# A change to a kernel

A Trainium2 kernel in raw Bass. Each change is traced through the code before it is run; then its result is given, and at the end why.

## The inputs

From the reference program:

~~~python
kernel_name = 'mk_cond_resid_d4_seqx_r4_8c1319'
~~~

The reference program's inputs, by name, type and shape:

~~~text
x: float32 [4, 512, 512]
fside_BxSx1_0: float32 [4, 512, 1]
cond_2048: float32 [4, 512]
L1_cond_W_emb: float32 [512, 1024]
L1_cond_b_emb: float32 [1024]
L1_cond_g_norm: float32 [512]
L1_cond_W_qkv: float32 [512, 1536]
L1_cond_g_q: float32 [32]
L1_cond_g_k: float32 [32]
L1_cond_W_out: float32 [512, 512]
L2_cond_W_ih: float32 [512, 1536]
L2_cond_W_hh: float32 [512, 1536]
L2_cond_b_ih: float32 [1536]
L2_cond_b_hh: float32 [1536]
L3_cond_ada_w: float32 [512, 3072]
L3_cond_ada_b: float32 [3072]
L3_cond_qkv_w: float32 [512, 6144]
L3_cond_qkv_b: float32 [6144]
L3_cond_out_w: float32 [2048, 512]
L3_cond_out_b: float32 [512]
L3_cond_ffn_w1: float32 [512, 2048]
L3_cond_ffn_b1: float32 [2048]
L3_cond_ffn_w2: float32 [2048, 512]
L3_cond_ffn_b2: float32 [512]
~~~

## The kernel

This version passes the check below. Parts that the changes do not touch are left out, as marked.

~~~python
from contextlib import ExitStack
import concourse.bass as bass
from concourse import mybir
F32 = mybir.dt.float32
F16 = mybir.dt.float16
I32 = mybir.dt.int32
I16 = mybir.dt.int16
U16 = mybir.dt.uint16
ALU = mybir.AluOpType
ACT = mybir.ActivationFunctionType
AX = mybir.AxisListType
P = 128
B, T, D = 4, 512, 512
TT = T // P
NT = B * TT
KD = D // P
# ... lines 17 to 22 left out
class Mem:
# ... lines 24 to 26 left out
    def sb(self, name, shape, dt=F32):
        return self.ctx.enter_context(self.nc.sbuf_tensor(self.phase + name, shape, dt))
    def ps(self, name, shape, dt=F32):
        return self.ctx.enter_context(self.nc.psum_tensor(self.phase + name, shape, dt))
# ... lines 31 to 38 left out
def at(i, n=1):
    return bass.ds(i, n)
class SplitBeside:
# ... lines 42 to 44 left out
        for src, hi, lo, scale in jobs:
# ... lines 46 to 59 left out
    def scalar(self, act):
        for j, (_, hi, _, scale) in enumerate(self.pieces):
            act.wait_ge(self.loaded[j % self.SLOTS], 16 * (j // self.SLOTS + 1))
            act.activation(hi, self.slot(j), ACT.Copy, scale=scale)
            act.activation(self.slot(j), self.slot(j), ACT.Copy, scale=scale).then_inc(self.scaled, 1)
    def pool(self, pool):
        for j, (_, hi, lo, _) in enumerate(self.pieces):
            pool.wait_ge(self.scaled, j + 1)
            pool.tensor_tensor(lo, self.slot(j), hi, ALU.subtract).then_inc(self.lo_done, 1)
def topk_phase(nc, X, const, x_in, side, cond, jobs):
    E = T * D // P
    with ExitStack() as ctx:
# ... lines 72 to 96 left out
        before = m.sb("before", [P, NT])
# ... lines 98 to 121 left out
        def _(sp):
            sp.dma_start(X[:], x_in.rearrange("b (t p) d -> p (b t) d", p=P)).then_inc(x_loaded, 16)
# ... lines 124 to 127 left out
        def _(act):
            act.preload_act_table(ACT.Exp)
            act.wait_ge(max_ready, 1)
            with act.Fori(0, NT) as n:
                act.activation(adj[:, at(n), :], X[:, at(n), :], ACT.Exp, bias=nmax[:, at(n)],
                               accum_out=rsum[:, at(n)]).then_inc(exp_done, 1)
            split.scalar(act)
        @block.gpsimd
        def _(pool):
            pool.wait_ge(adj_done, NT)
# ... lines 138 to 144 left out
        def _(pe):
# ... lines 146 to 176 left out
            pe.wait_ge(ties_counted, NT)
# ... lines 178 to 183 left out
        def _(dve):
# ... lines 185 to 195 left out
            dve.tensor_reduce(nmax[:], X[:], AX.X, ALU.max, negate=True).then_inc(max_ready, 1)
            dve.wait_ge(exp_done, NT)
# ... lines 198 to 214 left out
            for half, src in enumerate((hi, lo)):
# ... lines 216 to 223 left out
                def decide(g, k):
# ... lines 225 to 227 left out
                    dve.tensor_scalar(low[:, p], cand[:, p], after, None, ALU.subtract).then_inc(low_ready[g], 1)
# ... lines 229 to 232 left out
                    dve.scalar_tensor_tensor(out=cand[:, p], in0=ge[:, p], scalar=gain, in1=low[:, p],
                                             op0=ALU.mult, op1=ALU.add).then_inc(cand_ready[g], 1)
# ... lines 235 to 274 left out
            with dve.Fori(0, B) as b:
                for t in range(TT):
                    n = b * TT + t
                    dve.tensor_scalar(eq[:, at(n), :], adj[:, at(n), :], thrf[:, at(b)], None,
                                      ALU.is_equal, ALU.add, accum_out=ties[:, at(n)]).then_inc(ties_counted, 1)
# ... lines 280 to 282 left out
            with dve.Fori(0, B) as b:
                for t in range(TT):
# ... lines 285 to 287 left out
                    flat = lambda v: v.rearrange("p o d -> p (o d)")
                    xs, es = flat(X[:, at(n), :]), flat(eq[:, at(n), :])
                    dve.tensor_tensor_scan(r, es, zeros[:], before[:, at(n)], ALU.add, ALU.add).then_inc(dv, 1)
# ... lines 291 to 296 left out
                    dve.tensor_tensor(xs, xs, r, ALU.add).then_inc(dv, 1)
            n_dv[0] += 3 * NT
XS = 8.0
WS = 32.0
UNSCALE = 1.0 / (XS * WS)
def flat(v):
    return v.rearrange("p o d -> p (o d)")
def products(pe, out, left, right, start, stop):
    (lh, ll), (rh, rl) = left, right
    pe.matmul(out, lh, rh, start=start, stop=False)
    pe.matmul(out, lh, rl, start=False, stop=False)
    return pe.matmul(out, ll, rh, start=False, stop=stop)
def split_weights(nc, name, jobs):
    WIDE = 2048
    pieces = []
    for src, hi, lo, scale in jobs:
# ... lines 313 to 318 left out
    with ExitStack() as ctx:
# ... lines 320 to 331 left out
        def _(act):
            for j, (_, hi, _, w, scale) in enumerate(pieces):
                act.wait_ge(loaded[j % SLOTS], 16 * (j // SLOTS + 1))
                act.activation(hi, stage[:, j % SLOTS, 0:w], ACT.Copy, scale=scale).then_inc(hi_done, 1)
        @block.vector
        def _(dve):
            for j, (_, hi, lo, w, scale) in enumerate(pieces):
                dve.wait_ge(hi_done, j + 1)
                dve.scalar_tensor_tensor(out=lo, in0=stage[:, j % SLOTS, 0:w], scalar=scale, in1=hi, op0=ALU.mult,
                                         op1=ALU.subtract).then_inc(lo_done, 1)
class Heads:
    CREDIT = 2
    def __init__(self, m, S, PT, O, ident, scores, values, out, scale, lag=2):
        self.S, self.PT, self.O, self.ident = S, PT, O, ident
        self.scores, self.values, self.out, self.scale = scores, values, out, scale
# ... lines 347 to 367 left out
    def pe_scores(self, pe, h, t, u):
        pe.wait_ge(self.exp_done, u + 1)
        self.scores(pe, self.S[t % 2], h, t).then_inc(self.scores_ready, 1)
# ... lines 371 to 409 left out
    def dve_copy(self, dve, t, u):
        dve.wait_ge(self.exp_done, u + 1 + self.CREDIT)
        dve.reciprocal(self.rinv[:, t:t + 1], self.rsum[:, t:t + 1]).then_inc(self.rinv_ready, 1)
        dve.wait_ge(self.copied_a, u + 1 + self.CREDIT)
        slot = self.turned[:, t % self.slots]
        dve.tensor_tensor(slot[:, 1].rearrange("p s q -> p (s q)"), self.PT[t % 2],
                          slot[:, 0].rearrange("p s q -> p (s q)"), ALU.subtract).then_inc(self.copied_v, 1)
    def dve_out(self, dve, h, t, u):
        dve.wait_ge(self.pv_ready, u + 1 + self.slots)
        dve.wait_ge(self.rinv_ready, u + 1)
        dve.tensor_scalar(self.out(h, t), self.O[t % 2], self.rinv[:, t:t + 1], None, ALU.mult)\
           .then_inc(self.out_copied, 1)
    def run(self, eng, heads, first_unit, current, turn, done, beside=None, turn_lag=1, done_lag=None, tail=1,
# ... lines 423 to 435 left out
        self.parity, self.nth = 0, (1, 2)
        head(0, True, heads - 1)
        with eng.Fori(0, (heads - 1 - tail) // 2) as pair:
            for self.parity in (1, 0):
                self.nth = (pair + 2, pair + (3 - self.parity))
                head(pair * 2 + (2 - self.parity), False, heads)
        for h in range(heads - tail, heads):
            self.parity, self.nth = h % 2, ((h + 1) // 2 + 1, (h + 2) // 2 + 1)
            head(h, False, heads - 1 - h)
        end = first_unit + heads * TT
        for more in range(self.lag):
            for stage, lag in stages:
                if more < lag:
                    stage(heads - 1, TT + more - lag, end + more - lag)
class GroupedHeads(Heads):
    GROUP = 4
    def __init__(self, m, S, PT, O, ident, scores, values, out):
        super().__init__(m, S, PT, None, ident, scores, values, out, 1.0, lag=3)
        self.O = O
# ... lines 455 to 463 left out
    def pe_values(self, pe, h, t, u, groups):
# ... lines 465 to 468 left out
        bank, j = self.place(h, t)
        for s in range(TT):
            v = self.values(h, s)
            w = v[0].shape[-1]
            mm = products(pe, self.O[bank][:, j * w:(j + 1) * w], (slot[:, 0, s, :], slot[:, 1, s, :]), v,
# ... lines 474 to 483 left out
    def dve_copy(self, dve, t, u):
        dve.wait_ge(self.copied_a, u + 1 + self.CREDIT)
        slot = self.turned[:, t % self.slots]
        dve.tensor_tensor(slot[:, 1].rearrange("p s q -> p (s q)"), self.PT[t % 2],
                          slot[:, 0].rearrange("p s q -> p (s q)"), ALU.subtract).then_inc(self.copied_v, 1)
    def dve_out(self, dve, h, t, u, groups):
# ... lines 490 to 493 left out
        dve.reciprocal(self.rinv[:, half, :], self.rsum[:, half, :]).then_inc(self.rinv_ready, 1)
# ... lines 495 to 498 left out
        dve.tensor_tensor(o, self.O[half].rearrange("p (j d) -> p j d", j=n),
# ... lines 500 to 512 left out
def small_attention_phase(nc, X, const, a, W, Wo, store):
    H, DH = 16, 32
    EPS = 1e-6
    w_qkv, w_out = W, Wo
    with ExitStack() as ctx:
# ... lines 518 to 524 left out
        mod = m.sb("mod", [P, 2 * KD, B])
        ss = m.sb("ss", [P, NT])
        rstd = m.sb("rstd", [P, NT])
        tmp = m.sb("tmp", [P, 2, D])
        xn = m.sb("xn", [P, TT, D])
        y32 = m.sb("y32", [P, KD, T])
        yh, yl = m.sb("yh", [P, KD, T], F16), m.sb("yl", [P, KD, T], F16)
        raw = m.sb("raw", [P, TT, 2, D])
        w_emb = raw[:].rearrange("p t a d -> p t (a d)")
        vh, vl = m.sb("vh", [P, TT, D], F16), m.sb("vl", [P, TT, D], F16)
# ... lines 535 to 546 stand in the diff
        sq_done = m.sem("sq_done")
        ms_ready = m.sem("ms_ready")
        root_done = m.sem("root_done")
        rstd_ready = m.sem("rstd_ready")
        gg_ready = m.sem("gg_ready")
        xn_ready = m.sem("xn_ready")
# ... lines 553 to 555 left out
        yl_ready = m.sem("yl_ready")
        qkv_ready = m.sem("qkv_ready")
# ... lines 558 to 567 left out
        q_copied = m.sem("q_copied")
        k_copied = m.sem("k_copied")
        o_turned = m.sem("o_turned")
        oh_ready = m.sem("oh_ready")
        ol_ready = m.sem("ol_ready")
        y_out = m.sem("y_out")
        y_added = m.sem("y_added")
        x_added = m.sem("x_added")
        bank_free = m.sem("bank_free")
        vl_ready = m.sem("vl_ready")
# ... lines 578 to 588 stand in the diff
            sp.dma_start(c_T[:], a["cond_columns"]).then_inc(cond_loaded, 16)
            sp.dma_start(w_emb, a["L1_cond_W_emb"].rearrange("(k p) n -> p k n", p=P)).then_inc(cond_loaded, 16)
            sp.dma_start(b_emb[:], a["b_emb_columns"]).then_inc(cond_loaded, 16)
            sp.dma_start(g_norm[:], a["g_norm_columns"]).then_inc(cond_loaded, 16)
            for j, g in enumerate(("L1_cond_g_q", "L1_cond_g_k")):
                sp.dma_start(g_qk[:, j, :], a[g].rearrange("(o d) -> o d", o=1).broadcast_to([P, DH]))\
# ... lines 595 to 597 left out
        def _(pool):
            hs.credits(pool)
            pool.sem_inc(xT_ready, 1)
            pool.wait_ge(rstd_ready, 1)
            def norm_rows(b):
                pool.wait_ge(xT_ready, b * KD + 1)
                for t in range(TT):
                    n = b * TT + t
# ... lines 606 to 614 stand in the diff
                if b + 1 < B:
                    norm_rows(b + 1)
                store.pool(pool, b)
        @block.tensor
        def _(pe):
            pe.wait_ge(cond_loaded, 96)
            for f in range(2 * KD):
                for k in range(KD):
                    mm = pe.matmul(bank[0][:, f * B:(f + 1) * B], w_emb[:, k, f * P:(f + 1) * P], c_T[:, k, :],
# ... lines 624 to 650 stand in the diff
                    pe.wait_ge(k_copied, b * H + h + 1)
                    for i, src in enumerate((q4, k4)):
                        for t in range(TT):
                            mm = pe.transpose(q_bank[i][:, t * P:(t + 1) * P],
                                              src[:, t, h, :, :].rearrange("p f d -> p (f d)"),
                                              const["ident16"][:])
                    mm.then_inc(qk_turned, 1)
                pe.wait_ge(vl_ready, (b + 1) * TT + 1)
                pe.wait_ge(lo4_done, (b + 1) * TT * 2)
                turn_qk(0)
                def current(h, t, u):
                    if t == 0:
                        pe.wait_ge(q_copied, b * H + h + 2)
                        pe.wait_ge(k_copied, b * H + h + 2)
# ... lines 665 to 668 left out
                hs.run(H, hs_first, current, lambda h, t, u: hs.pe_turn(pe, t, u),
                       lambda h, t, u: hs.pe_values(pe, h, t, u, b * GROUPS), beside)
                for k in range(KD):
                    pe.wait_ge(hs.group_out, b * GROUPS + k + 3)
                    for t in range(TT):
# ... lines 674 to 679 stand in the diff
                    for k in range(KD):
                        mm = products(pe, qkv_bank[t % 2][:],
# ... lines 682 to 699 stand in the diff
                def high_parts(t):
                    for j, dst in enumerate((q4, k4)):
                        act.wait_ge(q_gained, b * TT * 2 + t * 2 + j + 1)
                        src = raw[:, t, j, :].rearrange("p (h d) -> p h d", h=H)
                        for e in range(2):
# ... lines 705 to 724 stand in the diff
                        copy_q(h + 1)
                hs.run(H, b * (H * TT), lambda h, t, u: hs.act_exp(act, h, t, u, b * GROUPS),
                       lambda h, t, u: hs.act_copy(act, t, u), lambda h, t, u: None, beside)
# ... lines 728 to 743 stand in the diff
                                  1.0 if f < KD else 0.0, ALU.add, ALU.add)
            dve.engine_nop().then_inc(mod_ready, 1)
            dve.wait_ge(mod_ready, 1)
            for f in range(KD):
                dve.tensor_scalar(mod[:, f, :], mod[:, f, :], g_norm[:, f:f + 1], XS, ALU.mult, ALU.mult)
            dve.tensor_scalar(mod[:, KD:2 * KD, :], mod[:, KD:2 * KD, :], XS, None, ALU.mult).then_inc(mod_ready, 1)
            dve.wait_ge(mod_ready, 2)
            dve.engine_nop().then_inc(mod_ready, 1)
            dve.sem_inc(bank_free, 2)
            dve.sem_inc(y_added, 2)
            dve.sem_inc(q_copied, 1)
# ... lines 755 to 772 stand in the diff
                    dve.wait_ge(ssq_ready, b * TT + t + 2)
                    dve.tensor_scalar(ssq[:, t, :], ssq[:, t, :], 1.0 / DH, EPS, ALU.mult, ALU.add)\
                       .then_inc(hms_ready, 1)
                    dve.wait_ge(hroot_done, b * TT + t + 1)
                    dve.reciprocal(rq[:, t, :], rq[:, t, :]).then_inc(rq_ready, 1)
                    dve.wait_ge(rq_ready, b * TT + t + 1)
                    for j in range(2):
                        v = raw[:, t, j, :].rearrange("p (h d) -> p h d", h=H)
                        r = rq[:, t, j * H:(j + 1) * H].rearrange("p (h o) -> p h o", o=1).broadcast_to([P, H, DH])
                        if j == 0:
                            dve.tensor_tensor(v, v, r, ALU.mult).then_inc(normed, 1)
                            dve.wait_ge(normed, b * TT + t + 1)
# ... lines 785 to 790 stand in the diff
                        for e in range(2):
# ... lines 792 to 800 stand in the diff
                        copy_k(h + 1)
                hs.run(H, b * (H * TT), lambda h, t, u: hs.dve_max(dve, t, u),
                       lambda h, t, u: hs.dve_copy(dve, t, u),
                       lambda h, t, u: hs.dve_out(dve, h, t, u, b * GROUPS), beside, turn_lag=2, done_lag=4)
# ... lines 805 to 819 stand in the diff
GIS = 64.0
def gate_input_phase(nc, X, const, a, w_ih, gi):
    G = 3 * KD
    with ExitStack() as ctx:
        m = Mem(nc, ctx, "gatein_")
# ... lines 825 to 827 left out
        xh, xl = m.sb("gi_xh", [P, KD, T], F16), m.sb("gi_xl", [P, KD, T], F16)
        bank = [m.ps(f"gbank{i}", [P, D]) for i in range(8)]
# ... lines 830 to 832 left out
        full = m.sb("gi_full", [P, 2, T])
# ... lines 834 to 836 left out
        out_bank = bank[4:8]
        gi_rz, gi_n = gi
        part_of = lambda g, e, b: gi_rz[:, :, g // KD, g % KD, e, at(b)].rearrange("p t o -> p (t o)")
        n_of = lambda g, b: gi_n[:, :, g - 2 * KD, at(b)].rearrange("p t o -> p (t o)")
# ... lines 841 to 845 left out
        def _(pool):
            with pool.Fori(0, B) as b:
                for t in range(TT):
                    pool.wait_ge(x_turned, b * KD)
                    pool.tensor_copy(x32[:, t, :], flat(X[:, at(b * TT + t), :])).then_inc(x_copied, 1)
        @block.tensor
        def _(pe):
            with pe.Fori(0, B) as b:
                pe.wait_ge(x_copied, (b + 1) * TT)
                pe.wait_ge(xl_ready, b * KD)
                for k in range(KD):
                    for t in range(TT):
                        mm = pe.transpose(bank[k][:, t * P:(t + 1) * P], x32[:, t, k * P:(k + 1) * P],
# ... lines 859 to 861 left out
                for g in range(G):
                    pe.wait_ge(out_taken, b * G + g + 1)
                    for k in range(KD):
                        mm = products(pe, out_bank[g % 4][:],
# ... lines 866 to 869 left out
        def _(act):
            act.wait_ge(col_ready, 2)
            act.sem_inc(out_taken, 4)
            with act.Fori(0, B) as b:
                for k in range(KD):
                    act.wait_ge(x_turned, b * KD + k + 1)
                    act.wait_ge(sum_ready, b * G)
                    act.activation(xh[:, k, :], bank[k][:], ACT.Copy, scale=XS).then_inc(xh_ready, 1)
                for g in range(G):
                    act.wait_ge(sum_ready, b * G + g + 1)
                    if g >= 2 * KD:
                        act.activation(n_of(g, b), out_bank[g % 4][:], ACT.Identity, bias=col[:, g:g + 1],
                                       scale=GS * UNSCALE).then_inc(out_taken, 1)
                        continue
                    act.wait_ge(lo_done, b * (2 * KD) + g + 1)
                    act.activation(full[:, g % 2, :], out_bank[g % 4][:], ACT.Identity,
                                   bias=col[:, g:g + 1], scale=GIS * UNSCALE).then_inc(out_taken, 1)
                    act.wait_ge(out_taken, b * G + g + 5)
                    act.activation(part_of(g, 0, b), full[:, g % 2, :], ACT.Copy).then_inc(hi_done, 1)
        @block.vector
        def _(dve):
            dve.wait_ge(bias_loaded, 32)
            dve.tensor_tensor(col[:, 0:2 * KD], bias[:, 0:2 * KD], bias[:, G:G + 2 * KD], ALU.add)
# ... lines 893 to 897 left out
            with dve.Fori(0, B) as b:
                for k in range(KD):
                    dve.wait_ge(xh_ready, b * KD + k + 1)
                    dve.scalar_tensor_tensor(out=xl[:, k, :], in0=bank[k][:], scalar=XS, in1=xh[:, k, :],
                                             op0=ALU.mult, op1=ALU.subtract).then_inc(xl_ready, 1)
                for g in range(2 * KD):
                    dve.wait_ge(hi_done, b * (2 * KD) + g + 1)
                    dve.tensor_tensor(part_of(g, 1, b), full[:, g % 2, :], part_of(g, 0, b), ALU.subtract)\
                       .then_inc(lo_done, 1)
class WeightStore:
    WIDE = 512
    SLOTS = 2
    def __init__(self, nc, a):
        def scratch(name, shape):
            return nc.dram_tensor(name, shape, F16, kind="Internal").ap()
# ... lines 913 to 917 left out
        rows = lambda w: w.rearrange("(k p) n -> p k n", p=P)
        qkv = rows(a["L3_cond_qkv_w"])
        W = self.WIDE
# ... lines 921 to 926 left out
        for src, dst in ((qkv[:, :, 2 * INNER:3 * INNER], self.v), (rows(a["L3_cond_out_w"]), self.out),
                         (rows(a["L3_cond_ffn_w1"]), self.w1), (rows(a["L3_cond_ffn_w2"]), self.w2)):
            n = src.shape[2]
            if n >= W:
                for q in range(src.shape[1]):
                    for c in range(0, n, W):
                        self.pieces.append((src[:, q, c:c + W], dst[:, :, q, c:c + W], False))
            else:
                for q in range(0, src.shape[1], W // n):
                    self.pieces.append((src[:, q:q + W // n, :],
                                        dst[:, :, q:q + W // n, :].rearrange("p e k n -> p e (k n)"), False))
    def place(self, m):
        self.given = m.sb("given_w", [P, self.SLOTS, self.WIDE])
        self.parts = m.sb("parts_w", [P, self.SLOTS, 2 * self.WIDE], F16)
# ... lines 941 to 944 left out
    def load(self, sp, j):
        src, s = self.pieces[j][0], j % self.SLOTS
        dst = self.given[:, s, :]
        if len(src.shape) == 3:
            dst = dst.rearrange("p (k n) -> p k n", k=src.shape[1])
        sp.dma_start(dst, src).then_inc(self.loaded[s], 16)
    def sync(self, sp):
# ... lines 952 to 954 left out
        for j, (_, dst, by_head) in enumerate(self.pieces):
# ... lines 956 to 960 left out
            sp.dma_start(dst, out).then_inc(self.stored[s], 16)
# ... lines 962 to 991 left out
def gru_phase(nc, X, const, a, w_hh, gi, x_out):
# ... lines 993 to 997 left out
    with ExitStack() as ctx:
# ... lines 999 to 1037 left out
        def _(sp):
# ... lines 1039 to 1048 left out
            for b in range(B):
                sp.wait_ge(added, (b + 1) * TT)
                sp.dma_start(xo[:, b * TT:(b + 1) * TT, :], X[:, b * TT:(b + 1) * TT, :]).then_inc(stored, 16)
            sp.wait_ge(stored, 16 * B)
        @block.tensor
        def _(pe):
# ... lines 1055 to 1120 left out
            pe.wait_ge(kept, T)
# ... lines 1122 to 1131 left out
        def _(act):
            act.preload_act_table_set("sigmoid_and_others")
            with act.Fori(0, T // 2) as pair:
                for par in range(2):
# ... lines 1136 to 1139 left out
                    act.activation(reset[:, A, :, LAST], r_in[:, A], ACT.Sigmoid, scale=1.0 / GS).then_inc(r_a, 1)
                    act.wait_ge(z_in_a, i + 2)
                    act.activation(z[:, A], z_in[:, A], ACT.Sigmoid, scale=1.0 / GS).then_inc(z_a, 1)
                    act.activation(keep[:, A, :, LAST], z_in[:, A], ACT.Sigmoid, scale=-1.0 / GS).then_inc(keep_a, 1)
                    act.wait_ge(n_in_a, i + 1)
                    act.activation(mix[:, A, :, 0], n_in[:, A, :, LAST], ACT.Tanh, scale=1.0 / GS).then_inc(n_a, 1)
                    act.wait_ge(r_in_b, i + 2)
                    act.activation(reset[:, Z, :, LAST], r_in[:, Z], ACT.Sigmoid, scale=1.0 / GS).then_inc(r_b, 1)
                    act.wait_ge(z_in_b, i + 2)
                    act.activation(z[:, Z], z_in[:, Z], ACT.Sigmoid, scale=1.0 / GS).then_inc(z_b, 1)
                    act.activation(keep[:, Z, :, LAST], z_in[:, Z], ACT.Sigmoid, scale=-1.0 / GS).then_inc(keep_b, 1)
                    act.wait_ge(n_in_b, i + 1)
                    act.activation(mix[:, Z, :, 0], n_in[:, Z, :, LAST], ACT.Tanh, scale=1.0 / GS).then_inc(n_b, 1)
                    act.wait_ge(state_b, i + 2)
                    act.wait_ge(state_a, i + 2)
                    act.activation(hist[:, :, :, at(i)].rearrange("p f b o -> p f (b o)"),
                                   state[:, 1 - par, :, :, LAST], ACT.Copy).then_inc(kept, 1)
        @block.vector
        def _(dve):
# ... lines 1159 to 1174 left out
            dve.tensor_tensor(parts[:, 0, 1, :, :, LAST], state[:, 0, :, :, LAST], parts[:, 0, 0, :, :, LAST],
                              ALU.subtract).then_inc(lo_a, 1)
# ... lines 1177 to 1186 left out
            with dve.Fori(0, T // 2) as pair:
                for par in range(2):
# ... lines 1189 to 1220 left out
                    dve.tensor_tensor(new_parts[:, 1, A, :, LAST], new[:, A, :, LAST], new_parts[:, 0, A, :, LAST],
                                      ALU.subtract).then_inc(lo_a, 1)
# ... lines 1223 to 1229 left out
                    dve.tensor_tensor(new_parts[:, 1, Z, :, LAST], new[:, Z, :, LAST], new_parts[:, 0, Z, :, LAST],
                                      ALU.subtract).then_inc(lo_b, 1)
            for w in range(NT):
                dve.wait_ge(back_turned, w + 1)
                dve.scalar_tensor_tensor(out=X[:, w, :], in0=turned[w % 2][:], scalar=1.0 / HS, in1=X[:, w, :],
                                         op0=ALU.mult, op1=ALU.add).then_inc(added, 1)
def dit_condition_phase(nc, const, a, store, mod, region, gates_dram, row_dram):
    with ExitStack() as ctx:
# ... lines 1238 to 1251 left out
        cols_ready, rows_ready, bv_ready, mapped = (m.sem(s) for s in ("cols", "rows", "bv_ready", "mapped"))
# ... lines 1253 to 1256 left out
        def _(sp):
            sp.dma_start(c_T[:], a["cond_columns"]).then_inc(side_loaded, 16)
            rows = a["L3_cond_ada_b"].rearrange("(o j d) -> o j d", o=1, d=D).broadcast_to([B, 6, D])
            sp.dma_start(b_row[:], rows).then_inc(side_loaded, 16)
# ... lines 1261 to 1293 left out
        def _(dve):
            dve.wait_ge(side_loaded, 64)
            v = bv[:, 2 * DIT_H:3 * DIT_H]
            dve.tensor_scalar(bvh[:], v, XS, None, ALU.mult).then_inc(bvh_ready, 1)
# ... lines 1298 to 1300 left out
            for i, j in enumerate(chunks):
                dve.wait_ge(rows_ready, i + 1)
                dve.tensor_tensor(row[:, i, :], row_sum[i][0:B, :], b_row[:, j, :], ALU.add).then_inc(row_ready, 1)
# ... lines 1304 to 1308 left out
            dve.scalar_tensor_tensor(out=ob[:], in0=row_sum[6][0:1, :], scalar=UNSCALE, in1=ob[:], op0=ALU.mult,
                                     op1=ALU.add).then_inc(ob_ready, 1)
def dit_phase(nc, const, a, store, mod, region, gates_dram, row_dram, x_in, out):
    H, DH = DIT_H, DIT_DH
    FT = MLP // P
    C = INNER // D
    with ExitStack() as ctx:
        m = Mem(nc, ctx, "dit_")
        X = m.sb("X", [P, TT, D])
        yh, yl = m.sb("yh", [P, KD, T], F16), m.sb("yl", [P, KD, T], F16)
        big = m.sb("big", [P, TT, INNER])
        O = big
        A = big[:, :, 0:D]
        xn = big[:, :, D:2 * D]
        y32 = big[:, :, 2 * D:3 * D]
# ... lines 1324 to 1330 left out
        cut = lambda r, k: r[:].rearrange("p e (k n) -> p e k n", k=k)
# ... lines 1332 to 1335 left out
        rows = m.sb("bias_rows", [P, 2, D])
# ... lines 1337 to 1341 left out
        rstd = m.sb("rstd", [P, TT])
        bank = [m.ps(f"bank{i}", [P, D]) for i in range(8)]
# ... lines 1344 to 1354 left out
        def scores(pe, s, h, t):
# ... lines 1356 to 1359 left out
        hs = Heads(
# ... lines 1361 to 1364 left out
            scale=UNSCALE * UNSCALE * float(DH) ** -0.5, lag=3)
# ... lines 1366 to 1371 left out
        def _(sp):
            sp.dma_start(qk_b[:], a["qkv_b_columns"]).then_inc(params_loaded, 16)
            sp.dma_start(b_1[:], a["ffn_b1_columns"]).then_inc(params_loaded, 16)
            sp.dma_start(rows[:, 0, :], row_dram.broadcast_to([P, D])).then_inc(params_loaded, 16)
# ... lines 1376 to 1378 left out
            with sp.Fori(0, B) as b:
                def load_qk(h, parity):
                    sp.dma_start(w_qk[:, parity], flat_head(store.qk[:, at(h)])).then_inc(wqk_loaded[parity], 16)
                sp.wait_ge(stored, b * (16 * TT))
                sp.dma_start(X[:], x_rows[:, at(b), :, :].rearrange("p o t d -> p (o t) d")).then_inc(x_loaded, 16)
                sp.dma_start(gates[:], gates_dram[at(b), :, :].broadcast_to([P, 2, D])).then_inc(gates_loaded, 16)
# ... lines 1385 to 1399 left out
                for t in range(TT):
                    sp.wait_ge(out_ready, b * TT + t + 1)
                    sp.dma_start(o_rows[:, at(b), t, :], X[:, t, :]).then_inc(stored, 16)
# ... lines 1403 to 1405 left out
        def _(pool):
# ... lines 1407 to 1410 left out
            pool.sem_inc(vl_ready, C)
            pool.wait_ge(params_loaded, 64)
            with pool.Fori(0, B) as b:
                pool.wait_ge(gates_loaded, (b + 1) * 16)
                pool.tensor_tensor(gb[:], gates[:], rows[:], ALU.mult).then_inc(gated, 1)
                pool.wait_ge(gated, b + 1)
                for t in range(TT):
                    pool.wait_ge(att_gated, b * TT + t + 3)
                    pool.tensor_tensor(A[:, t, :], A[:, t, :], gb[:, 0, :], ALU.add).then_inc(a_begun, 1)
                    pool.wait_ge(a_begun, b * TT + t + 1)
                    pool.tensor_tensor(A[:, t, :], A[:, t, :], X[:, t, :], ALU.add).then_inc(a_ready, 1)
                for t in range(TT):
                    pool.wait_ge(a_ready, b * TT + t + 1)
                    pool.tensor_tensor(X[:, t, :], A[:, t, :], X[:, t, :], ALU.add).then_inc(x_again, 1)
                    pool.wait_ge(x_again, (b * TT + t) * 2 + 1)
                    pool.tensor_tensor(X[:, t, :], X[:, t, :], gb[:, 1, :], ALU.add).then_inc(x_again, 1)
        @block.tensor
        def _(pe):
            pe.wait_ge(b_scaled, 1)
            with pe.Fori(0, B) as b:
# ... lines 1431 to 1439 left out
                with pe.Fori(0, TT) as t:
                    pe.wait_ge(yl_ready, b * (2 * KD) + KD)
                    for c in range(C):
                        pe.wait_ge(vl_ready, b * (TT * C) + t * C + (c + 1))
# ... lines 1444 to 1448 left out
                pe.wait_ge(vl_ready, (b + 1) * (TT * C) + C)
                def project(h, i, parity, nth, half):
                    if i == 0 and half == 0:
                        pe.wait_ge(wqk_loaded[parity], b * (16 * (H // 2)) + nth * 16)
# ... lines 1453 to 1497 left out
                with pe.Fori(0, FT // 4) as g:
                    pe.wait_ge(yl_ready, (b + 1) * (2 * KD))
# ... lines 1500 to 1517 left out
        def _(act):
            act.wait_ge(b_scaled, 1)
            act.sem_inc(hid_ready, 4)
            with act.Fori(0, B) as b:
# ... lines 1522 to 1554 left out
                with act.Fori(0, FT // 4) as g:
                    for j in range(4):
# ... lines 1557 to 1559 left out
                        act.activation(gelu[:, j % 2, :], work[j][:], ACT.Gelu, bias=b_1[:, at(g * 4 + j)],
                                       scale=UNSCALE).then_inc(hid_ready, 1)
# ... lines 1562 to 1644 left out
def program(nc, a, out):
    rows = lambda w: w.rearrange("(k p) n -> p k n", p=P)
# ... lines 1647 to 1652 left out
    with ExitStack() as ctx:
# ... lines 1654 to 1674 left out
        with ExitStack() as inner:
            X = Mem(nc, inner).sb("X", [P, NT, D])
            with ExitStack() as weights:
                w_qkv, w_out = parts(weights, "small_qkv", KD, 3 * D), parts(weights, "small_out", KD, D)
# ... lines 1679 to 1692 left out
        mod = m.sb("dit_mod", [P, 4, KD, B])
# ... lines 1694 to 1718 left out
~~~

## The check

Each version is built for the chip and then run in the instruction-level simulator with its race detector on. The run must end, and the outputs must be finite and agree with the reference within bounds. A version can fail by a data race, a semaphore race, a deadlock, NaN or inf, wrong values, a read of memory that it has not written, or a refusal by the build. The simulator fills memory that was never written with NaN and refuses most reads of bytes that still belong to an earlier tile.

## Change 1, to the kernel above

~~~diff
--- before.py
+++ after.py
@@ -535,12 +535,14 @@
         ssq = m.sb("ssq", [P, TT, 2 * H])
         rq = m.sb("rq", [P, TT, 2 * H])
         q4, k4 = m.sb("q4", [P, TT, H, 4, DH], F16), m.sb("k4", [P, TT, H, 4, DH], F16)
-        qT, kT = m.sb("qT", [P, H, T], F16), m.sb("kT", [P, H, T], F16)
-        O = y32
-        O_rows = y32[:].rearrange("p k (t c) -> p k t c", c=P)
-        oh, ol = yh, yl
+        qT, kT = m.sb("qT", [P, 2, T], F16), m.sb("kT", [P, 2, T], F16)
+        O = m.sb("attended", [P, KD, T])
+        O_rows = O[:].rearrange("p k (t c) -> p k t c", c=P)
+        oh, ol = m.sb("attended_hi", [P, KD, T], F16), m.sb("attended_lo", [P, KD, T], F16)
         bank = [m.ps(f"bank{i}", [P, D]) for i in range(6)]
-        q_bank = [m.ps(f"qbank{i}", [P, T], F16) for i in range(2)]
+        q_room = [m.ps(f"qbank{i}", [P, 2 * T], F16) for i in range(2)]
+        q_bank = [r[:, 0:T] for r in q_room]
+        x_bank = [r[:].bitcast(F32) for r in q_room] + [bank[0][:], bank[1][:]]
         cond_loaded = m.sem("cond_loaded")
         mod_sum = m.sem("mod_sum")
         mod_ready = m.sem("mod_ready")
@@ -578,11 +580,16 @@
         hs = GroupedHeads(
             m, S=[bank[0][:], bank[1][:]], PT=[bank[2][:], bank[3][:]], O=[bank[4][:], bank[5][:]],
             ident=const["ident"][:],
-            scores=lambda pe, s, h, t: pe.matmul(s, qT[:, h, t * P:(t + 1) * P], kT[:, h, :], start=True, stop=True),
+            scores=lambda pe, s, h, t: pe.matmul(s, qT[:, h % 2, t * P:(t + 1) * P], kT[:, h % 2, :], start=True,
+                                                 stop=True),
             values=lambda h, s: (vh[:, s, h * DH:(h + 1) * DH], vl[:, s, h * DH:(h + 1) * DH]),
             out=lambda g: O[:, g, :])
         GROUPS = H // hs.GROUP
         qkv_bank = bank[4:6]
+        QK, V_J = 2, 2
+        first_v = QK * TT
+        projections = [(t, j) for t in range(TT) for j in range(QK)] + [(t, V_J) for t in range(TT)]
+        place_of = {tj: n for n, tj in enumerate(projections)}
         block = ctx.enter_context(nc.Block())
         @block.sync
         def _(sp):
@@ -606,9 +613,10 @@
                     pool.tensor_tensor(xn[:, t, :], X[:, n, :], rstd[:, n:n + 1].broadcast_to([P, D]), ALU.mult)\
                         .then_inc(xn_ready, 1)
             norm_rows(0)
+            pool.wait_ge(rstd_ready, 2)
             for b in range(B):
                 for t in range(TT):
-                    pool.wait_ge(bank_free, b * 12 + t * 3 + 2 + 2)
+                    pool.wait_ge(bank_free, b * 12 + place_of[t, 1] + 1 + 2)
                     pool.wait_ge(ssq_ready, b * TT + t + 1)
                     pool.tensor_tensor(tmp[:].rearrange("p a d -> p (a d)"), raw[:, t].rearrange("p a d -> p (a d)"),
                                        raw[:, t].rearrange("p a d -> p (a d)"), ALU.mult).then_inc(square_ready, 1)
@@ -624,27 +632,27 @@
                                    start=(k == 0), stop=(k == KD - 1))
             mm.then_inc(mod_sum, 1)
             pe.wait_ge(mod_ready, 3)
-            with pe.Fori(0, B) as b:
+            def turn_x(b, ks):
                 pe.wait_ge(xn_ready, (b + 1) * TT)
-                for k in range(KD):
+                for k in ks:
                     for t in range(TT):
-                        mm = pe.transpose(bank[k][:, t * P:(t + 1) * P], xn[:, t, k * P:(k + 1) * P],
+                        mm = pe.transpose(x_bank[k][:, t * P:(t + 1) * P], xn[:, t, k * P:(k + 1) * P],
                                           const["ident"][:])
                     mm.then_inc(xT_ready, 1)
-                for t in range(TT):
-                    for j in range(3):
-                        n = t * 3 + j
-                        if n == 0:
-                            pe.wait_ge(yl_ready, (b + 1) * KD)
-                        pe.wait_ge(bank_free, b * 12 + n + 1)
-                        if j == 1:
-                            pe.wait_ge(vl_ready, b * TT + t + 1)
-                        for k in range(KD):
-                            mm = products(pe, qkv_bank[n % 2][:],
-                                          (yh[:, k, t * P:(t + 1) * P], yl[:, k, t * P:(t + 1) * P]),
-                                          (w_qkv[0][:, k, j * D:(j + 1) * D], w_qkv[1][:, k, j * D:(j + 1) * D]),
-                                          k == 0, k == KD - 1)
-                        mm.then_inc(qkv_ready, 1)
+            turn_x(0, range(KD))
+            def batch(b, more):
+                pe.wait_ge(yl_ready, (b + 1) * KD)
+                pe.wait_ge(y_added, b * TT + 2)
+                for n, (t, j) in enumerate(projections):
+                    pe.wait_ge(bank_free, b * 12 + n + 1)
+                    if n >= first_v + 2:
+                        pe.wait_ge(vl_ready, b * TT + (n - first_v))
+                    for k in range(KD):
+                        mm = products(pe, qkv_bank[n % 2][:],
+                                      (yh[:, k, t * P:(t + 1) * P], yl[:, k, t * P:(t + 1) * P]),
+                                      (w_qkv[0][:, k, j * D:(j + 1) * D], w_qkv[1][:, k, j * D:(j + 1) * D]),
+                                      k == 0, k == KD - 1)
+                    mm.then_inc(qkv_ready, 1)
                 hs_first = b * (H * TT)
                 def turn_qk(h):
                     pe.wait_ge(q_copied, b * H + h + 1)
@@ -674,6 +682,8 @@
                         mm = pe.transpose(bank[k][:, t * P:(t + 1) * P], O[:, k, t * P:(t + 1) * P],
                                           const["ident"][:])
                     mm.then_inc(o_turned, 1)
+                if more:
+                    turn_x(b + 1, (0, 1))
                 pe.wait_ge(ol_ready, (b + 1) * KD)
                 for t in range(TT):
                     pe.wait_ge(y_added, b * TT + t + 1)
@@ -682,18 +692,31 @@
                                       (oh[:, k, t * P:(t + 1) * P], ol[:, k, t * P:(t + 1) * P]),
                                       (w_out[0][:, k, :], w_out[1][:, k, :]), k == 0, k == KD - 1)
                     mm.then_inc(y_out, 1)
+                    if t == 0 and more:
+                        turn_x(b + 1, (2, 3))
+            with pe.Fori(0, B - 1) as b:
+                batch(b, True)
+            batch(B - 1, False)
         @block.scalar
         def _(act):
-            with act.Fori(0, NT) as n:
+            def squares(n):
                 act.wait_ge(sq_done, n)
                 act.activation(flat(tmp[:, 0:1, :]), flat(X[:, at(n), :]), ACT.Square, accum_out=ss[:, at(n)])\
                    .then_inc(sq_done, 1)
+            with act.Fori(0, TT) as n:
+                squares(n)
             act.wait_ge(ms_ready, 1)
-            act.activation(rstd[:], ss[:], ACT.Sqrt).then_inc(root_done, 1)
-            with act.Fori(0, B) as b:
+            act.activation(rstd[:, 0:TT], ss[:, 0:TT], ACT.Sqrt).then_inc(root_done, 1)
+            with act.Fori(TT, NT) as n:
+                squares(n)
+            act.wait_ge(ms_ready, 2)
+            act.activation(rstd[:, TT:NT], ss[:, TT:NT], ACT.Sqrt).then_inc(root_done, 1)
+            def high_rows(b):
                 for k in range(KD):
                     act.wait_ge(y_ready, b * KD + k + 1)
                     act.activation(yh[:, k, :], y32[:, k, :], ACT.Copy).then_inc(yh_ready, 1)
+            high_rows(0)
+            def batch(b, more):
                 def root(t):
                     act.wait_ge(hms_ready, b * TT + t + 1)
                     act.activation(rq[:, t, :], ssq[:, t, :], ACT.Sqrt).then_inc(hroot_done, 1)
@@ -705,20 +728,20 @@
                             slot = e if j == 0 else 2 * e
                             ins = act.activation(dst[:, t, :, slot, :], src, ACT.Copy)
                         ins.then_inc(hi4_done, 1)
-                for t in range(TT):
-                    for j in range(3):
-                        n = t * 3 + j
-                        act.wait_ge(qkv_ready, b * 12 + n + 1)
-                        dst, scale = (raw[:, t, j, :], UNSCALE) if j < 2 else (vh[:, t, :], XS * UNSCALE)
-                        act.activation(dst, qkv_bank[n % 2][:], ACT.Copy, scale=scale).then_inc(bank_free, 1)
-                        if t >= 1 and j < 2:
-                            (root, high_parts)[j](t - 1)
-                root(TT - 1)
+                for n, (t, j) in enumerate(projections):
+                    act.wait_ge(qkv_ready, b * 12 + n + 1)
+                    dst, scale = (raw[:, t, j, :], UNSCALE) if j < QK else (vh[:, t, :], XS * UNSCALE)
+                    act.activation(dst, qkv_bank[n % 2][:], ACT.Copy, scale=scale).then_inc(bank_free, 1)
+                    if QK <= n < first_v:
+                        (root, high_parts)[j](t - 1)
+                    if n == first_v:
+                        root(TT - 1)
+                    if n == first_v + 1:
+                        high_parts(TT - 1)
                 act.preload_act_table(ACT.Exp)
-                high_parts(TT - 1)
                 def copy_q(h):
                     act.wait_ge(qk_turned, b * H + h + 1)
-                    act.activation(qT[:, h, :], q_bank[0][:], ACT.Copy).then_inc(q_copied, 1)
+                    act.activation(qT[:, h % 2, :], q_bank[0], ACT.Copy).then_inc(q_copied, 1)
                 copy_q(0)
                 def beside(h, t, left):
                     if t == 1 and left:
@@ -728,16 +751,24 @@
                 for k in range(KD):
                     act.wait_ge(o_turned, b * KD + k + 1)
                     act.activation(oh[:, k, :], bank[k][:], ACT.Copy).then_inc(oh_ready, 1)
+                if more:
+                    act.preload_act_table(ACT.Sqrt)
+                    high_rows(b + 1)
+            with act.Fori(0, B - 1) as b:
+                batch(b, True)
+            batch(B - 1, False)
         @block.vector
         def _(dve):
             dve.wait_ge(cond_loaded, 96)
             dve.tensor_tensor(gg[:, 0, :], g_qk[:, 0, :], g_qk[:, 1, :], ALU.mult).then_inc(gg_ready, 1)
             dve.wait_ge(gg_ready, 1)
             dve.tensor_scalar(gg[:], gg[:], float(DH) ** -0.5, None, ALU.mult).then_inc(gg_ready, 1)
-            dve.wait_ge(sq_done, NT)
-            dve.tensor_scalar(ss[:], ss[:], 1.0 / D, EPS, ALU.mult, ALU.add).then_inc(ms_ready, 1)
-            dve.wait_ge(root_done, 1)
-            dve.reciprocal(rstd[:], rstd[:]).then_inc(rstd_ready, 1)
+            def row_scales(rows, nth):
+                dve.wait_ge(sq_done, rows.stop)
+                dve.tensor_scalar(ss[:, rows], ss[:, rows], 1.0 / D, EPS, ALU.mult, ALU.add).then_inc(ms_ready, 1)
+                dve.wait_ge(root_done, nth)
+                dve.reciprocal(rstd[:, rows], rstd[:, rows]).then_inc(rstd_ready, 1)
+            row_scales(slice(0, TT), 1)
             dve.wait_ge(mod_sum, 1)
             for f in range(2 * KD):
                 dve.tensor_scalar(mod[:, f, :], bank[0][:, f * B:(f + 1) * B], b_emb[:, f:f + 1],
@@ -755,18 +786,25 @@
             dve.sem_inc(k_copied, 1)
             dve.sem_inc(ssq_ready, 1)
             dve.sem_inc(vl_ready, 1)
-            with dve.Fori(0, B) as b:
-                for k in range(KD):
+            def modulated(b, ks):
+                for k in ks:
                     dve.wait_ge(xT_ready, b * KD + k + 2)
-                    dve.tensor_scalar(y32[:, k, :], bank[k][:], mod[:, k, at(b)], mod[:, KD + k, at(b)], ALU.mult,
+                    dve.tensor_scalar(y32[:, k, :], x_bank[k], mod[:, k, at(b)], mod[:, KD + k, at(b)], ALU.mult,
                                       ALU.add).then_inc(y_ready, 1)
+            def low_rows(b):
                 for k in range(KD):
                     dve.wait_ge(yh_ready, b * KD + k + 1)
                     dve.tensor_tensor(yl[:, k, :], y32[:, k, :], yh[:, k, :], ALU.subtract).then_inc(yl_ready, 1)
+            modulated(0, range(KD))
+            low_rows(0)
+            row_scales(slice(TT, NT), 2)
+            def batch(b, more):
+                def low_values(t):
+                    dve.wait_ge(bank_free, b * 12 + place_of[t, V_J] + 1 + 2)
+                    dve.scalar_tensor_tensor(out=vl[:, t, :], in0=qkv_bank[place_of[t, V_J] % 2][:],
+                                             scalar=XS * UNSCALE, in1=vh[:, t, :], op0=ALU.mult,
+                                             op1=ALU.subtract).then_inc(vl_ready, 1)
                 for t in range(TT):
-                    dve.wait_ge(bank_free, b * 12 + t * 3 + 3 + 2)
-                    dve.scalar_tensor_tensor(out=vl[:, t, :], in0=qkv_bank[(t * 3 + 2) % 2][:], scalar=XS * UNSCALE,
-                                             in1=vh[:, t, :], op0=ALU.mult, op1=ALU.subtract).then_inc(vl_ready, 1)
                     dve.wait_ge(square_ready, b * TT + t + 1)
                     dve.tensor_reduce(ssq[:, t, :], tmp[:].rearrange("p a (h d) -> p (a h) d", d=DH), AX.X, ALU.add)\
                        .then_inc(ssq_ready, 1)
@@ -785,6 +823,9 @@
                             dve.tensor_tensor(v, v, gg[:].broadcast_to([P, H, DH]), ALU.mult).then_inc(q_gained, 1)
                         else:
                             dve.tensor_tensor(v, v, r, ALU.mult).then_inc(q_gained, 1)
+                    if t == TT - 1:
+                        low_values(0)
+                        low_values(1)
                     for j, dst in enumerate((q4, k4)):
                         src = raw[:, t, j, :].rearrange("p (h d) -> p h d", h=H)
                         dve.wait_ge(hi4_done, b * TT * 2 + t * 2 + j + 1)
@@ -792,9 +833,11 @@
                             slot = 2 + e if j == 0 else 1 + 2 * e
                             ins = dve.tensor_tensor(dst[:, t, :, slot, :], src, dst[:, t, :, 0, :], ALU.subtract)
                         ins.then_inc(lo4_done, 1)
+                low_values(2)
+                low_values(3)
                 def copy_k(h):
                     dve.wait_ge(qk_turned, b * H + h + 1)
-                    dve.tensor_copy(kT[:, h, :], q_bank[1][:]).then_inc(k_copied, 1)
+                    dve.tensor_copy(kT[:, h % 2, :], q_bank[1]).then_inc(k_copied, 1)
                 copy_k(0)
                 def beside(h, t, left):
                     if t == 1 and left:
@@ -805,15 +848,25 @@
                 for k in range(KD):
                     dve.wait_ge(oh_ready, b * KD + k + 1)
                     dve.tensor_tensor(ol[:, k, :], bank[k][:], oh[:, k, :], ALU.subtract).then_inc(ol_ready, 1)
+                if more:
+                    modulated(b + 1, (0, 1))
+                rows = [flat(X[:, at(b * TT + t), :]) for t in range(TT)]
                 for t in range(TT):
-                    xs = flat(X[:, at(b * TT + t), :])
-                    dve.wait_ge(y_out, b * TT + t + 1)
-                    xr = xs.rearrange("p (k c) -> p k c", c=P)
+                    xr = rows[t].rearrange("p (k c) -> p k c", c=P)
                     dve.scalar_tensor_tensor(out=xr, in0=O_rows[:, :, t, :], scalar=1.0 / XS, in1=xr,
                                              op0=ALU.mult, op1=ALU.add).then_inc(x_added, 1)
+                    if t == 1 and more:
+                        modulated(b + 1, (2, 3))
+                for t in range(TT):
+                    dve.wait_ge(y_out, b * TT + t + 1)
                     dve.wait_ge(x_added, b * TT + t + 1)
-                    dve.scalar_tensor_tensor(out=xs, in0=qkv_bank[t % 2][:], scalar=UNSCALE, in1=xs,
+                    dve.scalar_tensor_tensor(out=rows[t], in0=qkv_bank[t % 2][:], scalar=UNSCALE, in1=rows[t],
                                              op0=ALU.mult, op1=ALU.add).then_inc(y_added, 1)
+                    if t == 0 and more:
+                        low_rows(b + 1)
+            with dve.Fori(0, B - 1) as b:
+                batch(b, True)
+            batch(B - 1, False)
 HS = 64.0
 RS = 256.0
 GS = HS * RS
~~~

### Trace

1. The hunks, in order.
 - Allocation: qT and kT shrink to two head slots. O, oh and ol get their own SBUF. Each q_room is [P, 2*T] F16, and x_bank is the two q_rooms as F32 plus bank[0] and bank[1].
 - Scores index h % 2. `projections` orders q and k for each t first, then the four v.
 - Pool: a wait on rstd_ready 2, and a new bank_free count.
 - PE: turn_x is split out, batch() replaces the loop body, and the transposes of b+1 move into the tail of batch b.
 - ACT: the squares and the Sqrt split into rows 0..3 and 4..15; high_rows is split out; the projection loop is reordered; qT slots change; a tail is added.
 - DVE: row_scales is called twice; modulated, low_rows and low_values are split out; the x_added loop is separated from the y_added loop.

2. PSUM. Six banks of 2 KiB and two q_rooms of 1024 * 2 = 2048 bytes make 16 KiB, all eight banks. The bitcast view is 512 fp32, one whole bank, so a transpose into `x_bank[k][:, t * P:(t + 1) * P]` stays inside it. Lines 518 to 524 are left out; no further PSUM tensor is printed in this phase.

3. Are the x_bank tiles free when they are rewritten? For k = 0, 1 PE writes the q_rooms after the heads. `pe.wait_ge(q_copied, b * H + h + 2)` at h = 15 asks 16b + 17, which is the credit plus all copies through this batch; k_copied is the same. For k = 2, 3 bank[0] and bank[1] held turned O; `pe.wait_ge(ol_ready, (b + 1) * KD)` precedes the t loop, and each ol follows its oh. In the other direction, turn_qk(0) follows `pe.wait_ge(yl_ready, (b + 1) * KD)`, which follows every modulated(b). Those lines order both directions.

4. Projection counts. place_of[t,1] = 2t + 1 and place_of[t,2] = 8 + t. PE at n waits bank_free 12b + n + 1; with credit 2 that means n - 1 copies, so item n - 2 has been copied out by ACT. For v, n = 10 waits vl_ready 4b + 2, which with credit 1 is vl(0), the reader of bank 4; n = 11 waits 4b + 3, which is vl(1). For n = 0, 1 of the next batch, `pe.wait_ge(y_added, b * TT + 2)` covers all four y_added of the previous batch. Pool at t = 0 waits 12b + 4, two copies, raw q and k. The counts agree.

5. Can low_values stall the middle? At t = 3 DVE raises hms_ready, ACT after copying n = 8 runs root(3), and DVE continues to q_gained. low_values(0) needs n = 8 copied, which precedes root(3). low_values(1) needs n = 9, which ACT copies right after root(3); PE at n = 9 needs only eight copies. Then high_parts(3) finds q_gained, and lo4 follows. low_values(2) and (3) come after lo4, when ACT can take n = 10 and 11. No cycle here.

6. Tail with more. PE does turn_x(b+1, (0, 1)), waits ol_ready, does t = 0 (y_added 4b + 1, already held), then turn_x (2, 3), then t = 1 (4b + 2, held). DVE does ol, modulated (0, 1), x_added 0 and 1, modulated (2, 3), x_added 2 and 3, then y_added 0 and low_rows(b + 1). ACT after oh runs high_rows(b + 1), fed by y_ready. t = 2 on PE needs y_added 4b + 3, which DVE gives before low_rows. xn of b + 1 comes from norm_rows(b + 1), behind xT_ready 4(b + 1) + 1. This tail can run. y32 no longer aliases O, so the early modulated does not touch attended rows.

7. The shared tmp. ACT squares write tmp[:, 0:1] up to n = 15, and Pool writes tmp as the square of raw. `pool.wait_ge(rstd_ready, 2)` stands between, and the second rstd_ready follows the second root, which follows the squares. Rows 0..3 of ss and rstd are disjoint from rows 4..15. Memory order holds, provided that the second rstd_ready arrives.

8. Does it arrive? The startup, walked by engine:
 - ACT: squares 0..3 raise sq_done to 4; `act.wait_ge(ms_ready, 1)`; Sqrt raises root_done to 1; squares 4..15 raise sq_done to 16; then `act.wait_ge(ms_ready, 2)`; then Sqrt; only then `high_rows(0)`, which raises yh_ready.
 - DVE: row_scales(0..4, 1) raises ms_ready to 1 and rstd_ready to 1; then mod; the credits; `modulated(0, range(KD))`; `low_rows(0)`; then `row_scales(slice(TT, NT), 2)`, which raises ms_ready to 2.

 The first parts proceed: rstd_ready 1 lets Pool run norm_rows(0), xn_ready reaches 4, PE runs turn_x(0), xT_ready reaches 5 with the credit, and modulated(0) raises y_ready to 4.

 Now DVE enters low_rows(0) with `dve.wait_ge(yh_ready, b * KD + k + 1)`, that is yh_ready >= 1. The printed producer is `act.activation(yh[:, k, :], y32[:, k, :], ACT.Copy).then_inc(yh_ready, 1)` in high_rows. ACT stands before it at ms_ready >= 2. The printed producer of the second ms_ready is row_scales, behind low_rows on DVE.

9. Is there a way out through a credit or another increment? DVE's printed credits are bank_free, y_added, q_copied, k_copied, ssq_ready and vl_ready; Pool's named one is xT_ready. Neither ms_ready nor yh_ready is among them. In the earlier version ms_ready had its one increment and a wait for 1, and yh_ready was waited at exactly its own count, k + 1, to protect the read of yh. `hs.credits` is left out, but it belongs to the heads' own semaphores. The ScalarE and VectorE queues are strict FIFO by the Trainium skill's PSUM page, so neither ACT nor DVE can step past its blocked wait.

10. Does anything fail sooner? Up to the block, Pool is held at rstd_ready 2 and PE in batch(0) at yl_ready 4; both stand downstream. Before that batch 0's normalisation, transposes and modulation and the squares of rows 4..15 have run, ordered as in steps 3 and 7. The new operands are legal: DVE reads one PSUM input, PE transposes fp32 into an fp32 view, and no Pool instruction touches PSUM.

11. Weighing: the cycle is ACT waiting for ms_ready 2, from DVE after low_rows(0), and DVE in low_rows(0) waiting for yh_ready 1, from ACT after that wait. It does not depend on timing and is met in the first batch's startup. The forecast is a deadlock.

Verdict before the run: it deadlocks (chance of passing: 3 in 100).

### Result

The version deadlocked.

~~~text
DeadlockException: Deadlock detected!
simulate(): machine quiescent with 16 timeline(s) still parked — deadlock:
  core 0 I-15208: parked on SemWait { wait: SyncWait { sync_type: semaphore, id: 120, ant_name: Some("small_yl_ready"), wait_mode: sem_ge_reg, wait_value: None, wait_reg: Some("PE_tmp_2712") }, receive_overhead_ns: 12 }
  core 0 I-1615: parked on SemWait { wait: SyncWait { sync_type: semaphore, id: 107, ant_name: Some("small_piece_lo"), wait_mode: sem_ge_imm, wait_value: Some(1), wait_reg: None }, receive_overhead_ns: 0 }
  core 0 I-1920: parked on SemWait { wait: SyncWait { sync_type: semaphore, id: 114, ant_name: Some("small_rstd_ready"), wait_mode: sem_ge_imm, wait_value: Some(2), wait_reg: None }, receive_overhead_ns: 8 }
  core 0 I-6801: parked on SemWait { wait: SyncWait { sync_type: semaphore, id: 112, ant_name: Some("small_ms_ready"), wait_mode: sem_ge_imm, wait_value: Some(2), wait_reg: None }, receive_overhead_ns: 8 }
  core 0 I-8073: parked on SemWait { wait: SyncWait { sync_type: semaphore, id: 119, ant_name: Some("small_yh_ready"), wait_mode: sem_ge_imm, wait_value: Some(1), wait_reg: None }, receive_overhead_ns: 7 }
[cut]
~~~

## Trying a fix

Step 8 found this cycle: I-6801 is ACT at `small_ms_ready` >= 2, and I-8073 is DVE at `small_yh_ready` >= 1. I-15208 and I-1920 are downstream. Swapping DVE's two calls supplies the second ms_ready first and is the smallest reordering.

~~~diff
--- before.py
+++ after.py
@@ -797,6 +797,6 @@
                     dve.tensor_tensor(yl[:, k, :], y32[:, k, :], yh[:, k, :], ALU.subtract).then_inc(yl_ready, 1)
             modulated(0, range(KD))
+            row_scales(slice(TT, NT), 2)
             low_rows(0)
-            row_scales(slice(TT, NT), 2)
             def batch(b, more):
                 def low_values(t):
~~~

After `modulated(0, range(KD))`, DVE waits only for sq_done 16, which ACT reaches without DVE's second ms_ready. Then ms_ready 2 frees Sqrt, root_done 2 frees the reciprocal, and ACT reaches `high_rows(0)`, which feeds low_rows(0). Counts and memory stay the same. rstd_ready 2 still follows Pool's first wait through xT_ready. The remaining risk is a fault in the heads or tail, which never ran; their printed counts agree, so passing is likely. Chance of passing: 85 in 100.

The patched version passed the check.

The run confirms that giving the second `ms_ready` before `low_rows(0)` removes the cycle, and that heads and tail then pass; no chip ran the patched version. The patch cures the fault. On DVE, `low_rows(0)`, and so batch 0's projections, now come behind the reciprocal of rows 4 to 15. Change 1 itself had already put the squares, the second `ms_ready` and the Sqrt of those rows before `high_rows(0)` on ACT, so only the reciprocal is a new wait. By the printed waits, placing `high_rows(0)` before `act.wait_ge(ms_ready, 2)` on ACT, with DVE's calls left in the order of change 1, would break the cycle too.

## Why change 1 failed

In the kernel before the change, one `ms_ready` covered all rows, and DVE gave it before any `yh_ready` wait, so no second round could close a loop.

The rule is that two in-order queues may not each hold, behind a blocked wait, the increment that the other needs. It comes from the code's wait order and the Trainium skill's PSUM page. A chip would hang too, since the debugging page names unsatisfiable waits as a cause (not run).

The trace in hindsight. Step 8 decided it, and the run of the patched version bears it out. The recount agrees: `xT_ready` reaches 4 + 1 = 5, PE at n needs n - 1 copies after the credit of 2, n = 10 and 11 wait for vl(0) and vl(1), and Pool's first `bank_free` wait is for 12b + 4.

Step 9 assumed that the unseen `hs.credits` raises neither semaphore; the two parked waits settle that. Step 2 left other PSUM tensors in the phase open; the patched version, which keeps these allocations, settles that they fit. The same pass supports the closings of steps 3 to 7 under the simulator. No second fault showed.

To carry over. When work that in-order engines hand to each other is split into rounds or reordered, write each engine's waits and increments in program order, and check that no wait stands before an increment on its own engine that must be given, directly or through another engine, for that wait to be met.
